# A change to a kernel

A Trainium2 kernel in raw Bass. Each change is traced through the code before it is run; then its result is given, and at the end why.

## The inputs

From the reference program:

~~~python
kernel_name = 'mk_conv_preact_d4_conv_nchw512_r2_067964'
~~~

The reference program's inputs, by name, type and shape:

~~~text
x: float32 [256, 256, 7, 7]
L0_conv_labels: int32 [256]
L0_conv_weight: float32 [42871, 256, 1, 1]
L0_conv_bias: float32 [42871]
L1_conv_w_qkv: float32 [768, 256, 1, 1]
L1_conv_w_dw: float32 [768, 1, 5, 5]
L1_conv_w_pw: float32 [768, 16, 1, 1]
L1_conv_w_proj: float32 [256, 512, 1, 1]
L1_conv_bn_gamma: float32 [256]
L1_conv_bn_beta: float32 [256]
L1_conv_bn_mean: float32 [256]
L1_conv_bn_var: float32 [256]
L2_conv_weight: float32 [1, 32, 1, 1]
L2_conv_bias: float32 [1, 32, 1, 1]
L2_conv_one: float32 [1, 32, 1]
L2_conv_zero: float32 [1, 32, 1]
L2_conv_theta: float32 [1, 2, 1, 1]
L2_conv_scale: float32 [1]
L3_conv_Wq: float32 [32, 256]
L3_conv_Wk: float32 [32, 256]
L3_conv_Wv: float32 [256, 256]
L3_conv_gamma: float32 [1]
~~~

## The kernel

This version passes the check below. Parts that the changes do not touch are left out, as marked.

~~~python
C = 256
HW = 7
S = HW * HW
NB = 16
YB = HW * NB
COLS = S * NB
HALF = COLS // 2
KT = C // 128
GS = 8
D = 16
MT = 6
TAPS = 5
PR = 2 * S
HC = 4
VC = 2 * D + 1
VO = 128 + 8
QKV = 3 * 128
NP = 64
QB_FILLS, SB_FILLS, DB_FILLS = 16, 4, 8
QB_CH, SB_CH, DB_CH = 6 * QB_FILLS, 6 * SB_FILLS, 3 * DB_FILLS
# ... lines 21 to 23 left out
def setup_phase(nc, bass, mybir, ins, W, n_classes):
# ... lines 25 to 29 left out
    with ctx:
        def sb(name, shape, dt=f32):
            return ctx.enter_context(nc.sbuf_tensor(name, shape, dt))
        def ps(name, shape):
            return ctx.enter_context(nc.psum_tensor(name, shape, f32))
        def sem(name):
            return ctx.enter_context(nc.semaphore(name))
# ... lines 37 to 40 left out
        earlier = sb("earlier", [128, KT, C])
# ... lines 42 to 59 left out
        loaded, labels_in = sem("loaded"), sem("labels_in")
        step = sem("step_v")
        ranked, found, turned = sem("ranked"), sem("found"), sem("turned")
        first_ok, place_ok, index_ok = sem("first_ok"), sem("place_ok"), sem("index_ok")
        gathered = sem("gathered")
        bn_rooted, bn_eps = sem("bn_rooted"), sem("bn_eps")
# ... lines 66 to 79 left out
        def _(sp):
            sp.dma_start(lab_row_i[:, :], ins["labels"].partition_broadcast(128)).then_inc(labels_in, 16)
            sp.dma_start(lab_col_i[:, :], ins["labels_by_row"]).then_inc(labels_in, 16)
# ... lines 83 to 86 left out
        def _(v):
# ... lines 88 to 99 left out
            link(v.tensor_tensor(same[:, :, :], same[:, :, :], earlier[:, :, :], ALU.mult))
            link(v.tensor_reduce(dups[:, :], same[:, :, :], AX.X, ALU.add))
# ... lines 102 to 104 left out
            for t in range(KT):
                v.tensor_scalar(place[:, t, :], iota[:, :], rank[:, t:t + 1], first[:, t:t + 1],
                                ALU.is_equal, ALU.mult).then_inc(place_ok, 1)
            v.wait_ge(found, 1)
            link(v.tensor_copy(uniq[:, :], p_uniq[:, :]))
            link(v.tensor_scalar(negative[:, :], uniq[:, :], 0.0, float(n_classes), ALU.is_lt, ALU.mult))
            link(v.tensor_tensor(wrapped[:, :], uniq[:, :], negative[:, :], ALU.add))
# ... lines 112 to 114 left out
            link(v.tensor_tensor(W["bn_scale"][:, :], bn_std[:, :], bn[:, 0, :], ALU.mult))
            link(v.tensor_tensor(bn_t[:, :], bn[:, 2, :], W["bn_scale"][:, :], ALU.mult))
            link(v.tensor_tensor(W["bn_shift"][:, :], bn[:, 1, :], bn_t[:, :], ALU.subtract))
            v.wait_ge(turned, 1)
            v.tensor_copy(W["w_sub"][:, :, :], p_w[:, :, :])
        @block.tensor
        def _(pe):
            pe.wait_ge(first_ok, 1)
            for u in range(KT):
                for t in range(KT):
                    mm = pe.matmul(p_rank[:, u:u + 1], greater[:, t, 128 * u:128 * u + 128],
                                   first[:, t:t + 1], start=(t == 0), stop=(t == KT - 1))
            mm.then_inc(ranked, 1)
            pe.wait_ge(place_ok, KT)
            for u in range(KT):
                for t in range(KT):
                    mm = pe.matmul(p_uniq[:, u:u + 1], place[:, t, 128 * u:128 * u + 128],
                                   lab_col[:, t:t + 1], start=(t == 0), stop=(t == KT - 1))
            mm.then_inc(found, 1)
            pe.wait_ge(gathered, 64)
            for u in range(KT):
                for t in range(KT):
                    mm = pe.transpose(p_w[:, t, 128 * u:128 * u + 128],
                                      rows[:, u, 128 * t:128 * t + 128], W["ident"][:, :])
            mm.then_inc(turned, 1)
        @block.gpsimd
        def _(pool):
            pool.wait_ge(loaded, 16 * len(loads))
            pool.tensor_scalar(bn_t[:, :], bn[:, 3, :], 1e-5, None, ALU.add).then_inc(bn_eps, 1)
            pool.memset(W["minus_half"][:, :], -0.5).then_inc(bn_eps, 1)
            pool.memset(W["plus_half"][:, :], 0.5)
            pool.wait_ge(bn_eps, 2)
            pool.tensor_tensor(bn_std[:, :], bn_t[:, :], W["minus_half"][:, 0:KT], ALU.pow).then_inc(bn_rooted, 1)
            pool.wait_ge(index_ok, 1)
            for u in range(KT):
                at = bass.IndirectOffsetOnAxis(ap=index[:, u:u + 1], axis=0)
                pool.indirect_dma_start(rows[:, u, :], None, ins["weight"], at).then_inc(gathered, 16)
                pool.indirect_dma_start(W["b_sub"][:, u:u + 1], None, ins["bias"], at).then_inc(gathered, 16)
            pool.wait_ge(gathered, 64)
def layer_one_phase(nc, bass, mybir, ins, W, dram, chunks):
    from contextlib import ExitStack
    f32 = mybir.dt.float32
# ... lines 157 to 161 left out
    with ctx:
        def sb(name, shape):
            return ctx.enter_context(nc.sbuf_tensor(name, shape, f32))
        def ps(name):
            return ctx.enter_context(nc.psum_tensor(name, [128, 512], f32))
        def sem(name):
            return ctx.enter_context(nc.semaphore(name))
        TW = KT * COLS
        half_a = sb("half_a", [128, 4 * TW])
        half_b = sb("half_b", [128, 2 * 8 * QKV])
# ... lines 172 to 178 stand in the diff
        qr = sb("qr", [128, 4, 2 * PR])
        kT = sb("kT", [PR, 2, 2, 128])
        vT = sb("vT", [PR, 2, 2, 2, HC, VC])
        vk = sb("vk", [128, 2, 2, 2, VO])
        rden = sb("rden", [128, 2, 8])
        den = sb("den", [128, 2, 8])
        oN = sb("oN", [128, 2, 2, 128])
        stat = sb("stat", [128, KT * NB])
# ... lines 187 to 196 stand in the diff
        z = [tiles(half_a[:, 2 * TW:3 * TW]), tiles(z_odd[:, :])]
        y = tiles(half_a[:, 3 * TW:4 * TW])
        raw = half_b[0:PR, :].rearrange("r (e w n) -> r e w n", e=2, w=8)
        ag = [tiles(half_a[:, 0:MT * COLS]), tiles(half_b[:, 0:MT * COLS])]
        x_in = [sem("x_in0"), sem("x_in1")]
        xb_in = [sem("xb_in0"), sem("xb_in1")]
        xb_st = [sem("xb_st0"), sem("xb_st1")]
        raw_st = [sem("raw_st0"), sem("raw_st1")]
        qd_in = [sem("qd_in0"), sem("qd_in1")]
# ... lines 206 to 214 stand in the diff
        vk_mm, vk_ev, out_mm, den_ok, rden_ok, on_ok = sem("vk_mm"), sem("vk_ev"), sem("out_mm"), sem("den_ok"), sem("rden_ok"), sem("on_ok")
        ot_mm, o_ev, xb_ok = sem("ot_mm"), sem("o_ev"), sem("xb_ok")
        dw_mm, dw_ev = sem("dw_mm"), sem("dw_ev")
        def by_image(ap):
            return ap.rearrange("p t (b s) -> p t b s", b=NB)
        def over_positions(ap):
            return ap.unsqueeze(3).to_broadcast([128, KT, NB, S])
        def wait(eng, s, count):
            if count > 0:
                eng.wait_ge(s, count)
        UN = 8
# ... lines 226 to 232 stand in the diff
            first, last = FILL_RANGE[F // FILLS]
            return first + (F % FILLS) * (last - first + 1) // FILLS
        fills = {}
        for F in range(2 * FILLS):
            fills.setdefault(step_of_fill(F), []).append(F)
# ... lines 238 to 256 stand in the diff
        for g in range(FIRST, LAST + 1):
            for slot in "abc":
                for what, k in PE_AT.get((g % UN, slot), ()):
                    n = chunk_for(g, what, k)
                    if n is not None:
                        turn[what, n, k] = len(turn)
        def pe_qkv(pe, g):
            c, e, w2 = g // UN, g % UN // 4, g % 4
            if g % UN == 0:
                pe.wait_ge(scaled, 2 * c + 2)
            for r in range(2):
                n, w = 2 * g + r, 2 * w2 + r
                wait(pe, raw_ev, n - 1)
                for t in range(KT):
                    mm = pe.matmul(p_qkv[r][0:PR, 0:QKV], z[c % 2][:, t, PR * w:PR * w + PR],
                                   W["w_qkv"][:, t, QKV * e:QKV * e + QKV], start=(t == 0), stop=(t == KT - 1))
                mm.then_inc(qkv_mm, 1)
# ... lines 274 to 282 stand in the diff
            if G == GA:
                pe.wait_ge(pw_in, 16)
# ... lines 285 to 292 stand in the diff
            for pr in range(2):
                w = 2 * w2 + pr
                for j in range(2):
                    m = 3 * e + 1 + j
                    mm = pe.matmul(p_qkv[G % 2][0:PR, 256 * pr + 128 * j:256 * pr + 128 * j + 128],
                                   ag[c % 2][:, m, PR * w:PR * w + PR], pwbd[:, m, :], start=True, stop=True)
            mm.then_inc(pw_mm, 1)
        def pe_vk(pe, G):
            if G < GA:
# ... lines 302 to 304 left out
            for pr in range(2):
                for c in range(HC):
                    mm = pe.matmul(p_vk[32 * c:32 * c + 32, 2 * VC * pr:2 * VC * pr + 2 * VC],
                                   kT[:, G % 2, pr, 32 * c:32 * c + 32], vT[:, G % 2, pr, :, c, :],
                                   start=True, stop=True)
            mm.then_inc(vk_mm, 1)
        def pe_out(pe, G):
            pe.wait_ge(vk_ev, 2 * (G + 1))
            pe.wait_ge(qr_ok, G + 1)
            wait(pe, on_ok, G)
            for pr in range(2):
                for i in range(2):
                    at = PR * pr + S * i
                    mm = pe.matmul(out_of[64 * i:64 * i + S, pr, 0:VO], qr[:, G % 4, at:at + S], vk[:, G % 2, pr, i, :],
                                   start=True, stop=True)
# ... lines 320 to 326 stand in the diff
        def pe_fill(pe, F):
            h, f = F // FILLS, F % FILLS
            qb = f // QB_FILLS
            QB, SB = F // QB_FILLS, F // SB_FILLS
# ... lines 331 to 362 stand in the diff
            for what, k in PE_AT.get((g % UN, slot), ()):
                n = chunk_for(g, what, k)
                if n is not None:
                    pe_group(pe, what, n, k)
        def pe_step(pe, g):
            def fill(slot):
# ... lines 369 to 380 stand in the diff
            fill(0)
            if 0 <= g - 3 < GT:
                pe_out(pe, g - 3)
            pe_slot(pe, g, "b")
            fill(1)
            if 0 <= g - 4 < GT:
# ... lines 387 to 389 left out
        def v_k(v, G):
            e, w2 = G % UN // 4, G % 4
            v.wait_ge(raw_ev, 2 * G + 2)
            wait(v, vk_mm, G - 1)
            v.tensor_scalar(kT[:, G % 2, :, :], raw[:, e, 2 * w2:2 * w2 + 2, 128:256], 0.0, None, ALU.max).then_inc(k_ok, 1)
        def v_vk(v, G):
# ... lines 396 to 398 left out
            src = p_vk[:, 0:4 * VC].rearrange("p (k n) -> p k n", k=4)
            v.tensor_tensor(dst[:, :, 0:128].rearrange("p k (c n) -> p k c n", c=HC),
                            src[:, :, 0:2 * D].unsqueeze(2).to_broadcast([128, 4, HC, 2 * D]),
                            W["mask_vo"][:, 0:128].rearrange("p (c n) -> p c n", c=HC).unsqueeze(1).to_broadcast([128, 4, HC, 2 * D]),
                            ALU.mult).then_inc(vk_ev, 1)
            v.tensor_tensor(dst[:, :, 128:VO], src[:, :, 2 * D:VC].to_broadcast([128, 4, 8]),
                            W["mask_vo"][:, 128:VO].unsqueeze(1).to_broadcast([128, 4, 8]),
                            ALU.mult).then_inc(vk_ev, 1)
        def v_norm_out(v, G):
            v.wait_ge(out_mm, G + 1)
            v.tensor_scalar(den[:, :, :], out_of[:, :, 128:VO], 1e-15, None, ALU.add).then_inc(den_ok, 1)
            v.wait_ge(den_ok, G + 1)
            v.reciprocal(rden[:, :, :], den[:, :, :]).then_inc(rden_ok, 1)
            v.wait_ge(rden_ok, G + 1)
            wait(v, ot_mm, G - 1)
# ... lines 414 to 419 stand in the diff
                    v.wait_ge(x_in[n % 2], 16 * (n // 2 + 1))
                    if n > 0:
                        v.wait_ge(pg_mm, turn["stat", n - 1, 3] + 1)
                else:
                    v.wait_ge(pg_read, turn["l0", n, 3] + 1)
# ... lines 425 to 431 stand in the diff
                v.tensor_tensor(by_image(dst), by_image(xa[n % 2]), over_positions(mean[:, :, :]),
                                ALU.subtract).then_inc(centred, 1)
            elif what == "square_sum":
                v.wait_ge(squared, 2 * n + k + 1)
                src = z[n % 2] if k == 0 else y
# ... lines 437 to 446 stand in the diff
                v.tensor_tensor(by_image(dst), by_image(dst), over_positions(rstd[:, :, :]),
                                ALU.mult).then_inc(scaled, 1)
            elif what == "l0":
# ... lines 450 to 456 stand in the diff
                v.wait_ge(pg_mm, turn["proj", n, k] + 1)
                if k == 0:
                    if n < chunks:
                        v.wait_ge(xb_ok, 2 * (n + 1))
# ... lines 461 to 467 stand in the diff
                n = chunk_for(g, what, k)
                if n is not None:
                    v_group(v, what, n, k)
        def v_step(v, g):
            if 0 <= g - 1 < GA:
                v_k(v, g - 1)
            v_slot(v, g, "a")
            if 0 <= g - 2 < GT:
                v_vk(v, g - 2)
            v_slot(v, g, "b")
            if 0 <= g - 3 < GT:
                v_norm_out(v, g - 3)
            v_slot(v, g, "c")
        def a_raw(a, g):
            e, w2 = g % UN // 4, g % 4
            for r in range(2):
                n, w = 2 * g + r, 2 * w2 + r
                a.wait_ge(qkv_mm, n + 1)
                if w == 0:
                    wait(a, raw_st[e], 16 * (g // UN))
                    wait(a, k_ok, g - 4)
                    wait(a, q_mm, g - 4)
                a.activation(raw[:, e, w, :], p_qkv[r][0:PR, 0:QKV], ACT.Copy).then_inc(raw_ev, 1)
        def a_v(a, G, src):
            wait(a, vk_mm, G - 1)
            for i in range(2):
                a.activation(vT[:, G % 2, :, i, :, 0:2 * D], src.rearrange("r q (c n) -> r q c n", c=HC), ACT.Copy,
                             scale=W["image_of"][:, i:i + 1]).then_inc(v_ok, 1)
        def a_kv_of_agg(a, G):
            a.wait_ge(pw_mm, G - GA + 1)
            src = p_qkv[G % 2][0:PR, :].rearrange("r (q n) -> r q n", q=2)
            wait(a, vk_mm, G - 1)
            a.activation(kT[:, G % 2, :, :], src[:, :, 0:128], ACT.Relu)
            a_v(a, G, src[:, :, 128:256])
# ... lines 502 to 508 stand in the diff
            if F % DB_FILLS == 0:
                wait(a, agg_st[DB % 2], 32 * (DB // 2))
            at = 3 * (F % DB_FILLS)
            a.activation(agg_out[:, DB % 2, at:at + 3, :].rearrange("p s n -> p (s n)"), p_dw[:, 0:3 * PR],
                         ACT.Copy).then_inc(dw_ev, 1)
        def a_out(a, G):
            P, e, w2 = G // UN, G % UN // 4, G % 4
            a.wait_ge(ot_mm, G + 1)
            if G % UN == 0 and P >= 2:
                a.wait_ge(pg_mm, turn["proj", P - 2, 3] + 1)
            a.activation(o[:, P % 2, e, 2 * PR * w2:2 * PR * w2 + 2 * PR].rearrange("p (r i s) -> p r i s", r=2, i=2),
                         turned_of[:, :, 0:128].rearrange("p r (i s) -> p r i s", i=2)[:, :, :, 0:S],
                         ACT.Copy).then_inc(o_ev, 1)
        def a_square(a, n, k):
            a.wait_ge(centred, 2 * n + k + 1)
            if k == 0:
                wait(a, qkv_mm, 16 * (n - 1))
                a.activation(z[n % 2], y, ACT.Square).then_inc(squared, 1)
# ... lines 527 to 532 stand in the diff
            for m in range(KT):
                a.activation(xb[:, P % 2, m, :], xa[P % 2][:, m, :], ACT.Identity,
                             bias=W["bn_shift"][:, m:m + 1]).then_inc(xb_ok, 1)
        def a_step(a, g):
            c, u = g // UN, g % UN
            def fill(slot):
# ... lines 539 to 565 stand in the diff
        def sp_store_raw(sp, c, e):
            sp.wait_ge(raw_ev, 16 * c + 8 * e + 8)
            h, w0 = c // (chunks // 2), UN * (c % (chunks // 2))
            sp.dma_start(qt[h][:, w0:w0 + UN, QKV * e:QKV * e + QKV], raw[:, e, :, :]).then_inc(raw_st[e], 16)
        def sp_load_part(sp, P):
            sp.wait_ge(xb_st[P % 2], 16 * (P // 2))
            sp.dma_start(xb[:, P % 2, :, :], xpart[P - chunks]).then_inc(xb_in[P % 2], 16)
        def sp_store_part(sp, P):
            sp.wait_ge(pg_read, turn["proj", P, 3] + 1)
            dst = xpart[P] if P < chunks else x2_out[P - chunks]
            sp.dma_start(dst, xb[:, P % 2, :, :]).then_inc(xb_st[P % 2], 16)
        def sp_load_qd(sp, QB):
            per = FILLS // QB_FILLS
            h, qb = QB // per, QB % per
            if qb == 0:
                for e in range(2):
                    sp.wait_ge(raw_st[e], 16 * (chunks // 2) * (h + 1))
            wait(sp, dw_mm, QB_FILLS * (QB - 1))
            sp.dma_start(qd[:, QB % 2, :, :], qt[h][:, :, QB_CH * qb:QB_CH * qb + QB_CH]).then_inc(qd_in[QB % 2], 16)
# ... lines 585 to 591 stand in the diff
            sp.wait_ge(dw_ev, DB_FILLS * (DB + 1))
            for cp in range(2):
                at = DB_CH * (2 * db + cp)
                sp.dma_start(agg[h][:, at:at + DB_CH, :],
                             agg_out[NP * cp:NP * cp + NP, DB % 2, :, :]).then_inc(agg_st[DB % 2], 16)
        def sp_load_agg(sp, c):
            h, w0 = c // (chunks // 2), UN * (c % (chunks // 2))
# ... lines 599 to 601 left out
            if c == 0:
                sp.wait_ge(raw_ev, 2 * (GA - UN) + 2)
                sp.wait_ge(xb_ok, 2 * chunks)
            elif c == 1:
                sp.wait_ge(qr_ok, GA)
                sp.wait_ge(k_ok, GA)
                for e in range(2):
                    sp.wait_ge(raw_st[e], 16 * chunks)
            else:
                sp.wait_ge(pw_mm, UN * (c - 1))
            for m in range(MT):
                sp.dma_start(ag[c % 2][:, m, :].rearrange("p (w n) -> p w n", w=UN),
                             agg[h][w0:w0 + UN, 128 * m:128 * m + 128, :].rearrange("w p n -> p w n")
                             ).then_inc(ag_in[c % 2], 16)
        def sp_step(sp, g):
            c, u = g // UN, g % UN
            if g % 4 == 0 and 4 <= g <= GA:
                sp_store_raw(sp, (g - 4) // UN, (g - 4) // 4 % 2)
            if u == 0 and 0 <= c - 2 < NP2:
                sp_store_part(sp, c - 2)
            if u == 2 and chunks <= c < NP2:
                sp_load_part(sp, c)
            if u == 3 and 0 <= c and c + 2 < chunks:
                sp_load_x(sp, c + 2)
            if g == GA - 3:
                sp_load_agg(sp, 0)
            if u == 1 and 1 <= c - chunks + 1 < chunks:
                sp_load_agg(sp, c - chunks + 1)
            for F in fills.get(g, ()):
                if F % SB_FILLS == 0 and F // SB_FILLS + 1 < 2 * FILLS // SB_FILLS and F > 0:
                    sp_load_tw(sp, F // SB_FILLS + 1)
                QB = F // QB_FILLS + 1
                if F % QB_FILLS == 0 and F > 0 and QB < 2 * FILLS // QB_FILLS and QB % (FILLS // QB_FILLS) > 1:
                    sp_load_qd(sp, QB)
            for h in range(2):
                if g == (h + 1) * GA // 2 + 1:
                    for QB in range(2):
                        sp_load_qd(sp, h * FILLS // QB_FILLS + QB)
            for F in fills.get(g - 1, ()):
                if F % DB_FILLS == DB_FILLS - 1:
                    sp_store_agg(sp, F // DB_FILLS)
        block = ctx.enter_context(nc.Block())
        @block.sync
        def _(sp):
# ... lines 646 to 651 stand in the diff
                sp_step(sp, g)
            for b in range(2):
                sp.wait_ge(xb_st[b], 16 * chunks)
        @block.tensor
        def _(pe):
            pe.wait_ge(ones_ok, 5)
            for g in range(FIRST, LAST + 1):
                pe_step(pe, g)
        @block.vector
        def _(v):
            for n in range(2):
                for pr in range(2):
                    v.tensor_copy(vT[:, n, pr, :, :, 2 * D:VC].rearrange("p i c o -> p i (c o)"),
                                  W["image_of"][:, :].unsqueeze(2).to_broadcast([PR, 2, HC])).then_inc(ones_ok, 1)
            v.memset(p_out[:, :], 1.0).then_inc(ones_ok, 1)
            v.wait_ge(ones_ok, 5)
            for g in range(FIRST, LAST + 1):
                v_step(v, g)
        @block.scalar
        def _(a):
            for g in range(FIRST, LAST + 1):
# ... lines 673 to 684 stand in the diff
    ALU = mybir.AluOpType
    ACT = mybir.ActivationFunctionType
    AX = mybir.AxisListType
    ctx = ExitStack()
    G = C // GS
    GR = 2 * G
    BH = NB // 2
    with ctx:
        def sb(name, shape):
            return ctx.enter_context(nc.sbuf_tensor(name, shape, f32))
        def ps(name, shape):
            return ctx.enter_context(nc.psum_tensor(name, shape, f32))
        def sem(name):
            return ctx.enter_context(nc.semaphore(name))
# ... lines 699 to 703 left out
        def scaled(it, k):
# ... lines 705 to 710 left out
        stat = [sb("stat2", [128, KT * NB]), sb("stat3", [128, KT * NB])]
        mean = [sb("mean2", [128, KT, NB]), sb("mean3", [128, KT, NB])]
        var = [sb("var2", [128, KT * NB]), sb("var3", [128, KT * NB])]
        rstd = [sb("rstd2", [128, KT, NB]), sb("rstd3", [128, KT, NB])]
# ... lines 715 to 718 left out
        hot_exact = ctx.enter_context(nc.sbuf_tensor("hot_exact", [GR, HALF], mybir.dt.bfloat16))
        spread_exact = ctx.enter_context(nc.sbuf_tensor("spread_exact", [GR, KT, 128], mybir.dt.bfloat16))
        countdown = sb("countdown", [GR, HALF])
        ruler = sb("ruler", [GR, HW * BH])
        s_sb = sb("s_sb", [GR, HALF])
        hot = sb("hot", [GR, HALF])
# ... lines 725 to 729 left out
        dist = sb("dist", [GR, 2, HW * BH])
        dist2 = sb("dist2", [GR, 2, HW * BH])
        gauss = sb("gauss", [GR, 2, HW * BH])
        dsum = sb("dsum", [GR, HALF])
        gap_sim = sb("gap_sim", [GR, HALF])
        sim = sb("sim", [GR, HALF])
        simsq = sb("simsq", [GR, HALF])
        gate = sb("gate", [GR, HALF])
# ... lines 738 to 743 left out
        qv = sb("qv", [128, KT, NB])
        gapc = sb("gapc", [128, KT * NB])
        gapm = sb("gapm", [128, KT, NB])
# ... lines 747 to 752 left out
        hh = sb("hh", [PR, 8, C])
# ... lines 754 to 759 left out
        p_wide = ps("p_wide", [128, 2, 512])
        p_group = ps("p_group", [128, 2, 512])
# ... lines 762 to 770 left out
        sems = {name: sem("p2_" + name) for name in names}
        def done(ins_, name):
            return ins_.then_inc(sems[name], 1)
        def wait(eng, name, count):
            if not isinstance(count, int) or count > 0:
                eng.wait_ge(sems[name], count)
# ... lines 777 to 805 left out
        def v_centre(v, it, k):
            wait(v, f"mean{k + 2}", it + 1)
# ... lines 808 to 824 left out
        def v_scale(v, it, k):
            wait(v, f"rstd{k + 2}", it + 1)
# ... lines 827 to 851 left out
        def v_dist(v, it):
            v_then(v, it, v.tensor_scalar(idx[:, :], last[:, :], -1.0, float(S), ALU.mult, ALU.add), "idx")
            for r in range(1, HW):
# ... lines 855 to 859 left out
                wait(v, "row", (HW - 1) * it + r)
# ... lines 861 to 968 left out
        def pe_stat(pe, it, k, n):
            wait(pe, f"sum{k + 2}", 2 * it + n + 1)
            if n == 1:
                wait(pe, f"mean{k + 2}", it + 1)
            else:
                wait(pe, f"var{k + 2}", it)
# ... lines 975 to 980 left out
        def pe_group_sum(pe, src, name):
            for t in range(KT):
                for i in range(2):
                    mm = pe.matmul(p_group[G * i:G * i + G, 0, 0:HALF], sel[:, t, :], by_half(src[:, t, :])[:, i],
                                   start=(t == 0), stop=(t == KT - 1))
            done(mm, name)
        def pe_spread(pe, sel_rows, src, t, name):
            for i in range(2):
                mm = pe.matmul(p_rows[t][:, i, 0:HALF], sel_rows[G * i:G * i + G, t, :],
# ... lines 990 to 1014 left out
        def pe_fg(pe, it):
            wait(pe, "z3", it + 1)
            wait(pe, "x4_ok", 2 * it - 1)
            for t in range(KT):
                for h in range(2):
                    mm = pe.matmul(p_a[2 * G * h:2 * G * h + 2 * G, 0, 0:HALF], W["wqk"][:, t, :],
                                   z3[it % 2][:, t, HALF * h:HALF * h + HALF], start=(t == 0), stop=(t == KT - 1))
            done(mm, "fg_mm")
        def pe_scores(pe, it):
            wait(pe, "fg_ev", 4 * it + 4)
            for h in range(2):
                for q in range(4):
                    f, g = (two_images(t[:, :], 4 * h + q) for t in (f_sb, g_sb))
                    mm = pe.matmul(p_a[0:PR, h, PR * q:PR * q + PR], g, f, start=True, stop=True)
                done(mm, "score_mm")
        def pe_hh(pe, it, n):
# ... lines 1031 to 1035 left out
            for q in range(2):
                for t in range(KT):
                    mm = pe.matmul(p_b[0:PR, n % 2, C * q:C * q + C], two_images(z3[it % 2][:, t, :], 2 * n + q),
                                   W["wv"][:, t, :], start=(t == 0), stop=(t == KT - 1))
                done(mm, "hh_mm")
        def pe_turn(pe, it):
            wait(pe, "probs", it + 1)
            for h in range(2):
                wait(pe, "hh_ev", 4 * it + 3 + h)
                for q in range(4):
                    mm = pe.transpose(p_b[0:PR, h, PR * q:PR * q + PR], sc[:, h, q, :], W["ident"][0:PR, 0:PR])
                done(mm, "bt_mm")
        def pe_out(pe, it, m):
            for h in range(2):
# ... lines 1050 to 1052 left out
                for q in range(4):
                    mm = pe.matmul((p_a, p_b)[m][:, h, PR * q:PR * q + PR],
# ... lines 1055 to 1085 left out
        def a_square(a, it, k):
            wait(a, f"centred{k + 2}", it + 1)
            done(a.activation(sq[k][:, :, :], zc[k][:, :, :], ACT.Square), f"squared{k + 2}")
# ... lines 1089 to 1091 left out
        def a_gap(a, it):
            wait(a, "gap_mm", it + 1)
            done(a.activation(gap_sim[:, :], p_group[0:GR, 0, 0:HALF], ACT.Copy,
                              scale=W["g_par"][:, 2:3]), "gap_ev")
# ... lines 1096 to 1149 left out
        def g_root(g, it, k):
            wait(g, f"var{k + 2}", it + 1)
# ... lines 1152 to 1155 left out
            done(g.tensor_tensor(rstd[k][:, :, :].rearrange("p t b -> p (t b)"), var[k][:, :], W["minus_half"][:, :],
                                 ALU.pow), f"rstd{k + 2}")
# ... lines 1158 to 1199 left out
        def _(sp):
# ... lines 1201 to 1203 left out
            sp.wait_ge(sems["stored"], 16 * chunks)
# ... lines 1205 to 1229 left out
def program(nc, ins, out, chunks, n_classes):
# ... lines 1231 to 1233 left out
    f32 = mybir.dt.float32
    x2 = nc.dram_tensor("x2_scratch", (chunks, 128, KT, COLS), f32, kind="Internal").ap()
    xpart = nc.dram_tensor("x1_scratch", (chunks, 128, KT, COLS), f32, kind="Internal").ap()
    qt = nc.dram_tensor("qkv_scratch", (2, PR, NP, 3 * C), f32, kind="Internal").ap()
    agg = nc.dram_tensor("agg_scratch", (2, NP, 3 * C, PR), f32, kind="Internal").ap()
    ctx = ExitStack()
    with ctx:
        W = {}
        for name, shape in (
            ("w_qkv", [128, KT, 3 * C]), ("w_proj", [128, 4, C]), ("wv", [128, KT, C]), ("wqk", [128, KT, 64]),
            ("w_sub", [128, KT, C]), ("b_sub", [128, KT]), ("mask8", [128, 128]), ("mask_vo", [128, VO]),
            ("ident", [128, 128]), ("image_of", [PR, 2]), ("bn_scale", [128, KT]), ("bn_shift", [128, KT]),
            ("g_par", [64, 4]), ("theta", [64, 3]), ("gamma", [128, 1]),
            ("minus_half", [128, KT * NB]), ("plus_half", [64, NB // 2]),
        ):
            W[name] = ctx.enter_context(nc.sbuf_tensor(name, shape, f32))
        setup_phase(nc, bass, mybir, ins, W, n_classes)
        layer_one_phase(nc, bass, mybir, ins, W, (qt, agg, xpart, x2), chunks)
        gate_and_attention_phase(nc, bass, mybir, W, x2, out, ins, chunks)
def constants():
    import numpy as np
    f = np.float32
    p = np.arange(128)
    pair_image = np.arange(PR) // S
    i = np.arange(COLS) // S % 2
    xs, ys = np.divmod(np.arange(S), HW)
    g = np.arange(32)
    return {
        "c_mask8": (p[:, None] // GS == p[None] // GS).astype(f),
        "c_mask_vo": np.concatenate([p[:, None] // D == p[None] // D, p[:, None] // D == np.arange(8)[None]], 1).astype(f),
        "c_ident": np.eye(128, dtype=f),
        "c_image_of": (pair_image[:, None] == np.arange(2)[None]).astype(f),
        "c_earlier": (np.arange(C)[None, None] < (128 * np.arange(KT)[None, :, None] + p[:, None, None])).astype(f),
        "c_iota": np.broadcast_to(np.arange(C, dtype=f), (128, C)).copy(),
        "c_sel": (16 * np.arange(KT)[None, :, None] + p[:, None, None] // GS == g[None, None]).astype(f),
        "c_spread": (16 * np.arange(KT)[None, :, None] + p[None, None] // GS == np.tile(g, 2)[:, None, None]).astype(f),
        "c_countdown": np.broadcast_to((S - (ys * HW + xs)).astype(f)[None, None, :], (64, NB // 2, S)).reshape(64, HALF).copy(),
        "c_ruler": np.broadcast_to(np.arange(HW, dtype=f)[None, None, :], (64, NB // 2, HW)).reshape(64, -1).copy(),
        "c_pair_g": ((i[None] == np.arange(2)[:, None]) * -BIG).astype(f),
        "c_pair_f": (i[None] != np.arange(2)[:, None]).astype(f),
    }
def kernel(x, L0_conv_labels, L0_conv_weight, L0_conv_bias, L1_conv_w_qkv, L1_conv_w_dw, L1_conv_w_pw,
# ... lines 1276 to 1279 left out
    import numpy as np
# ... lines 1281 to 1283 left out
    x = np.asarray(x)
    chunks = x.shape[0] // NB
    n_classes = L0_conv_weight.shape[0]
    def contiguous(a):
        return np.ascontiguousarray(a)
    def heads(a):
        a = np.asarray(a)
        r = a.reshape((2, 8, 3, D) + a.shape[1:])
        return np.moveaxis(r, 2, 1)
    wq = np.asarray(L1_conv_w_qkv).reshape(3 * C, C)
    w_qkv = heads(wq).reshape(3 * C, KT, 128).transpose(2, 1, 0)
    w_pw = heads(np.asarray(L1_conv_w_pw).reshape(3 * C, D)).reshape(MT, 8, D, D)
    pwbd = np.zeros((8, D, MT, 8, D), np.float32)
# ... lines 1297 to 1310 stand in the diff
    arrays = {
# ... lines 1312 to 1318 stand in the diff
            L1_conv_bn_gamma, L1_conv_bn_beta, L1_conv_bn_mean, L1_conv_bn_var)]).transpose(2, 0, 1)),
        "g_par": contiguous(np.tile(np.stack([np.asarray(a).reshape(32) for a in (
            L2_conv_weight, L2_conv_bias, L2_conv_one, L2_conv_zero)], 1), (2, 1))),
        "theta": np.concatenate([np.asarray(L2_conv_theta).reshape(2), np.asarray(L2_conv_scale).reshape(1)]),
        "gamma": np.asarray(L3_conv_gamma).reshape(1),
# ... lines 1324 to 1326 left out
    ins = {n: nc.dram_tensor("in_" + n, a.shape, mybir.dt.from_np(a.dtype), kind="ExternalInput").ap()
           for n, a in arrays.items()}
    out = nc.dram_tensor("out", (chunks, 128, KT, COLS), mybir.dt.float32, kind="ExternalOutput").ap()
    program(nc, ins, out, chunks, n_classes)
    r = run_bass_kernel_spmd(nc, [{"in_" + n: a for n, a in arrays.items()}], core_ids=[0])
    got = r.results[0]["out"].reshape(chunks, 128, KT, NB, HW, HW)
    return contiguous(got.transpose(0, 3, 2, 1, 5, 4).reshape(x.shape))
~~~

## The check

Each version is built for the chip and then run in the instruction-level simulator with its race detector on. The run must end, and the outputs must be finite and agree with the reference within bounds. A version can fail by a data race, a semaphore race, a deadlock, NaN or inf, wrong values, a read of memory that it has not written, or a refusal by the build. The simulator fills memory that was never written with NaN and refuses most reads of bytes that still belong to an earlier tile. The race detector takes semaphore waits and drains, with what follows from them, as order. Queue order serves between TensorE's matmuls and transposes, except in the row-tile case below; on another engine it does not order a compute instruction's write after an earlier compute instruction's read, whatever the distance. It also counts as data races, when nothing orders them, two engines on one PSUM bank and 32-partition quadrant, reads included; two matmuls from different row tiles of one tiling mode into one bank and quadrant; and two Pool instructions in which different Q7 cores both read or both write the same 16 partitions, the cores being counted from each operand's start partition. A wait on an engine's compute instruction covers its earlier compute instructions. Most reads of SBUF or PSUM bytes last written under another tensor's name are refused, padding included.

## Change 1, to the kernel above

~~~diff
--- before.py
+++ after.py
@@ -172,7 +172,7 @@
         z_odd = sb("z_odd", [128, TW])
         xb = sb("xb", [128, 2, KT, COLS])
         qd = sb("qd", [PR, 2, NP, QB_CH])
-        tw = sb("tw", [PR, 2, SB_CH, PR])
+        tw = sb("tw", [PR, 2, 2, SB_CH, S])
         agg_out = sb("agg_out", [128, 2, DB_CH, PR])
         pwbd = sb("pwbd", [128, MT, 128])
         o = sb("o", [128, 2, 2, COLS])
@@ -187,10 +187,14 @@
         mean = sb("mean", [128, KT, NB])
         var = sb("var", [128, KT * NB])
         rstd = sb("rstd", [128, KT, NB])
+        std = sb("std", [128, KT * NB])
+        root = sb("root", [128, KT * NB])
+        error = sb("error", [128, KT * NB])
         p_qkv = [ps("p_qkv0"), ps("p_qkv1")]
-        p_q, p_vk, p_out, p_ot, p_g, p_dw = ps("p_q"), ps("p_vk"), ps("p_out"), ps("p_ot"), ps("p_g"), ps("p_dw")
+        p_turn, p_vk, p_out, p_dw = ps("p_turn"), ps("p_vk"), ps("p_out"), ps("p_dw")
+        p_g = [ps("p_g0"), ps("p_g1")]
         out_of = p_out[:, :].rearrange("p (r n) -> p r n", r=2)
-        turned_of = p_ot[:, :].rearrange("p (r n) -> p r n", r=2)
+        turned_of = p_turn[:, :].rearrange("p (r n) -> p r n", r=2)
         def tiles(ap):
             return ap.rearrange("p (t n) -> p t n", n=COLS)
         xa = [tiles(half_a[:, 0:TW]), tiles(half_a[:, TW:2 * TW])]
@@ -206,9 +210,10 @@
         tw_in = [sem("tw_in0"), sem("tw_in1")]
         agg_st = [sem("agg_st0"), sem("agg_st1")]
         ag_in = [sem("ag_in0"), sem("ag_in1")]
-        pw_in, ones_ok = sem("pw_in"), sem("ones_ok")
+        pw_in, ones_ok, blank_ok = sem("pw_in"), sem("ones_ok"), sem("blank_ok")
         summed, mean_ok, centred, squared = sem("summed"), sem("mean_ok"), sem("centred"), sem("squared")
         rstd_ok, scaled = sem("rstd_ok"), sem("scaled")
+        std_ok, guess_ok, error_ok = sem("std_ok"), sem("guess_ok"), sem("error_ok")
         pg_mm, pg_read = sem("pg_mm"), sem("pg_read")
         qkv_mm, raw_ev, q_mm, qr_ok, pw_mm = sem("qkv_mm"), sem("raw_ev"), sem("q_mm"), sem("qr_ok"), sem("pw_mm")
         k_ok, v_ok = sem("k_ok"), sem("v_ok")
@@ -226,7 +231,7 @@
         GA = UN * chunks
         GT = 2 * GA
         NP2 = 2 * chunks
-        FIRST, LAST = -UN - 2, GT + UN
+        FIRST, LAST = -UN - 1, GT + UN
         FILLS = 3 * C // 6
         FILL_RANGE = ((GA // 2 + 4, GA - 6), (GA + 5, GA + 48))
         def step_of_fill(F):
@@ -238,19 +243,19 @@
         def fill_in(g, slot):
             mine = fills.get(g, [])
             return mine[slot] if slot < len(mine) else None
-        PE_AT = {(1, "a"): [("stat", 1)], (2, "b"): [("l0", 0)], (2, "c"): [("l0", 1)], (3, "a"): [("l0", 2)],
-                 (3, "b"): [("l0", 3)], (4, "a"): [("stat", 2)], (4, "c"): [("proj", 0)], (5, "b"): [("stat", 3)],
-                 (5, "c"): [("proj", 1)], (6, "a"): [("proj", 2)], (6, "c"): [("proj", 3)], (7, "a"): [("stat", 0)]}
-        V_AT = {(0, "c"): [("square_sum", 0)], (1, "b"): [("var", 0)], (2, "a"): [("scale", 0)],
-                (2, "c"): [("l0", 0)], (3, "a"): [("l0", 1)], (3, "b"): [("l0", 2)], (3, "c"): [("l0", 3), ("sum", 1)],
-                (4, "a"): [("centre", 1)], (5, "a"): [("proj", 0)], (5, "b"): [("square_sum", 1)],
-                (5, "c"): [("var", 1)], (6, "a"): [("proj", 1)], (6, "b"): [("proj", 2)], (6, "c"): [("sum", 0)],
-                (7, "a"): [("proj", 3), ("scale", 1)], (7, "c"): [("centre", 0)]}
+        PE_AT = {(1, "b"): [("stat", 1)], (2, "c"): [("l0", 0)], (3, "a"): [("l0", 1)], (3, "b"): [("l0", 2)],
+                 (3, "c"): [("l0", 3)], (4, "b"): [("stat", 2)], (5, "a"): [("proj", 0)], (5, "c"): [("proj", 1)],
+                 (6, "a"): [("stat", 3)], (6, "b"): [("proj", 2)], (7, "a"): [("proj", 3)], (7, "c"): [("stat", 0)]}
+        V_AT = {(0, "a"): [("centre", 0)], (1, "a"): [("square_sum", 0)], (1, "c"): [("var", 0)], (2, "b"): [("scale", 0)],
+                (3, "a"): [("l0", 0)], (3, "b"): [("l0", 1)], (3, "c"): [("l0", 2)], (4, "a"): [("l0", 3), ("sum", 1)],
+                (4, "c"): [("centre", 1)], (5, "b"): [("proj", 0)], (5, "c"): [("square_sum", 1)],
+                (6, "a"): [("proj", 1)], (6, "b"): [("var", 1)], (6, "c"): [("proj", 2)],
+                (7, "a"): [("scale", 1)], (7, "b"): [("proj", 3), ("sum", 0)]}
         def chunk_for(g, what, k):
             c, u = g // UN, g % UN
             if what == "proj":
                 return c - 1 if 0 <= c - 1 < NP2 else None
-            ahead = (what, k) in (("sum", 0), ("stat", 0), ("centre", 0)) and u >= 6
+            ahead = (what, k) in (("sum", 0), ("stat", 0))
             n = c + 2 if ahead else c + 1
             return n if 0 <= n < chunks else None
         turn = {}
@@ -274,9 +279,9 @@
         def pe_q_turn(pe, G):
             e, w2 = G % UN // 4, G % 4
             pe.wait_ge(raw_ev, 2 * G + 2)
-            wait(pe, qr_ok, G)
+            wait(pe, o_ev, G - 3)
             for pr in range(2):
-                mm = pe.transpose(p_q[:, PR * pr:PR * pr + PR], raw[:, e, 2 * w2 + pr, 0:128], W["ident"][0:PR, 0:PR])
+                mm = pe.transpose(p_turn[:, PR * pr:PR * pr + PR], raw[:, e, 2 * w2 + pr, 0:128], W["ident"][0:PR, 0:PR])
             mm.then_inc(q_mm, 1)
         def pe_pointwise(pe, G):
             c, e, w2 = (G - GA) // UN, G % UN // 4, G % 4
@@ -285,8 +290,8 @@
                 pe.wait_ge(raw_ev, 2 * GA)
             if G % UN == 0:
                 pe.wait_ge(ag_in[c % 2], 16 * MT * (c // 2 + 1))
-            pe.wait_ge(qr_ok, G)
-            pe.matmul(p_q[:, 0:2 * PR], pwbd[:, 3 * e, :], ag[c % 2][:, 3 * e, 2 * PR * w2:2 * PR * w2 + 2 * PR],
+            pe.wait_ge(o_ev, G - 3)
+            pe.matmul(p_turn[:, 0:2 * PR], pwbd[:, 3 * e, :], ag[c % 2][:, 3 * e, 2 * PR * w2:2 * PR * w2 + 2 * PR],
                       start=True, stop=True).then_inc(q_mm, 1)
             if G >= GA + 2:
                 pe.wait_ge(v_ok, 2 * (G - 1))
@@ -320,7 +325,7 @@
             mm.then_inc(out_mm, 1)
         def pe_out_turn(pe, G):
             pe.wait_ge(on_ok, G + 1)
-            wait(pe, o_ev, G)
+            pe.wait_ge(qr_ok, min(G + 4, GT))
             for pr in range(2):
                 mm = pe.transpose(turned_of[:, pr, 0:128], oN[:, G % 2, pr, :], W["ident"][:, :])
             mm.then_inc(ot_mm, 1)
@@ -331,32 +336,33 @@
             if F % QB_FILLS == 0:
                 pe.wait_ge(qd_in[QB % 2], 16 * (QB // 2 + 1))
             if F % SB_FILLS == 0:
-                pe.wait_ge(tw_in[SB % 2], 16 * (SB // 2 + 1))
+                pe.wait_ge(tw_in[SB % 2], 64 * (SB // 2 + 1))
             wait(pe, dw_ev, F)
             for s in range(3):
                 for cp in range(2):
                     ch = DB_CH * 2 * (f // DB_FILLS) + DB_CH * cp + 3 * (f % DB_FILLS) + s
                     mm = pe.matmul(p_dw[NP * cp:NP * cp + NP, PR * s:PR * s + PR], qd[:, QB % 2, :, ch - QB_CH * qb],
-                                   tw[:, SB % 2, 6 * (F % SB_FILLS) + 2 * s + cp, :], start=True, stop=True)
+                                   tw[:, SB % 2, :, 6 * (F % SB_FILLS) + 2 * s + cp, :], start=True, stop=True)
             mm.then_inc(dw_mm, 1)
         def pe_group(pe, what, n, k):
             i = turn[what, n, k]
-            wait(pe, pg_read, i)
+            bank = p_g[i % 2]
+            wait(pe, pg_read, i - 1)
             if what == "stat":
                 pe.wait_ge(summed, 4 * n + k + 1)
-                mm = pe.matmul(p_g[:, 0:KT * NB], W["mask8"][:, :], stat[:, :], start=True, stop=True)
+                mm = pe.matmul(bank[:, 0:KT * NB], W["mask8"][:, :], stat[:, :], start=True, stop=True)
             elif what == "l0":
                 m, h = k // 2, k % 2
                 pe.wait_ge(scaled, 2 * n + 1)
                 for t in range(KT):
-                    mm = pe.matmul(p_g[:, 0:HALF], W["w_sub"][:, t, 128 * m:128 * m + 128],
+                    mm = pe.matmul(bank[:, 0:HALF], W["w_sub"][:, t, 128 * m:128 * m + 128],
                                    y[:, t, HALF * h:HALF * h + HALF], start=(t == 0), stop=(t == KT - 1))
             else:
                 m, h = k // 2, k % 2
                 pe.wait_ge(o_ev, UN * (n + 1))
                 q0 = 0 if n < chunks else 2
                 for e in range(2):
-                    mm = pe.matmul(p_g[:, 0:HALF], W["w_proj"][:, q0 + e, 128 * m:128 * m + 128],
+                    mm = pe.matmul(bank[:, 0:HALF], W["w_proj"][:, q0 + e, 128 * m:128 * m + 128],
                                    o[:, n % 2, e, HALF * h:HALF * h + HALF], start=(e == 0), stop=(e == 1))
             mm.then_inc(pg_mm, 1)
         def pe_slot(pe, g, slot):
@@ -369,12 +375,12 @@
                 F = fill_in(g, slot)
                 if F is not None:
                     pe_fill(pe, F)
-            if 0 <= g < GA:
-                pe_qkv(pe, g)
             if 0 <= g - 1 < GA:
                 pe_q_turn(pe, g - 1)
             elif GA <= g - 1 < GT:
                 pe_pointwise(pe, g - 1)
+            if 0 <= g < GA:
+                pe_qkv(pe, g)
             pe_slot(pe, g, "a")
             if 0 <= g - 2 < GT:
                 pe_vk(pe, g - 2)
@@ -414,6 +420,8 @@
             v.tensor_tensor(oN[:, G % 2, :, :].rearrange("p r (h d) -> p r h d", h=8),
                             out_of[:, :, 0:128].rearrange("p r (h d) -> p r h d", h=8),
                             rden[:, :, :].unsqueeze(3).to_broadcast([128, 2, 8, D]), ALU.mult).then_inc(on_ok, 1)
+        def group(key):
+            return p_g[turn[key] % 2]
         def v_group(v, what, n, k):
             if what == "sum":
                 if k == 0:
@@ -425,7 +433,7 @@
                 v.tensor_reduce(stat[:, :], by_image(xa[n % 2]), AX.X, ALU.add).then_inc(summed, 1)
             elif what == "centre":
                 v.wait_ge(pg_mm, turn["stat", n, 2 * k] + 1)
-                v.tensor_scalar(mean[:, :, :].rearrange("p t b -> p (t b)"), p_g[:, 0:KT * NB],
+                v.tensor_scalar(mean[:, :, :].rearrange("p t b -> p (t b)"), group(("stat", n, 2 * k))[:, 0:KT * NB],
                                 1.0 / (GS * S), None, ALU.mult).then_inc(pg_read, 1)
                 v.wait_ge(pg_read, turn["stat", n, 2 * k] + 1)
                 dst = y if k == 0 else z[n % 2]
@@ -437,10 +445,20 @@
                 v.tensor_reduce(stat[:, :], by_image(src), AX.X, ALU.add).then_inc(summed, 1)
             elif what == "var":
                 v.wait_ge(pg_mm, turn["stat", n, 2 * k + 1] + 1)
-                v.tensor_scalar(var[:, :], p_g[:, 0:KT * NB], 1.0 / (GS * S), 1e-5,
+                v.tensor_scalar(var[:, :], group(("stat", n, 2 * k + 1))[:, 0:KT * NB], 1.0 / (GS * S), 1e-5,
                                 ALU.mult, ALU.add).then_inc(pg_read, 1)
             elif what == "scale":
-                v.wait_ge(rstd_ok, 2 * n + k + 1)
+                at = 2 * n + k
+                flat = rstd[:, :, :].rearrange("p t b -> p (t b)")
+                v.wait_ge(std_ok, at + 1)
+                v.reciprocal(root[:, :], std[:, :]).then_inc(guess_ok, 1)
+                v.wait_ge(guess_ok, at + 1)
+                v.tensor_tensor(error[:, :], root[:, :], var[:, :], ALU.mult).then_inc(error_ok, 1)
+                v.wait_ge(error_ok, 2 * at + 1)
+                v.scalar_tensor_tensor(error[:, :], error[:, :], -0.5, root[:, :], ALU.mult, ALU.mult).then_inc(error_ok, 1)
+                v.wait_ge(error_ok, 2 * at + 2)
+                v.scalar_tensor_tensor(flat, error[:, :], 1.5, root[:, :], ALU.add, ALU.mult).then_inc(rstd_ok, 1)
+                v.wait_ge(rstd_ok, at + 1)
                 if k == 1:
                     v.wait_ge(squared, 2 * n + 2)
                 dst = y if k == 0 else z[n % 2]
@@ -450,7 +468,7 @@
                 m, h = k // 2, k % 2
                 v.wait_ge(pg_mm, turn["l0", n, k] + 1)
                 cols = xa[n % 2][:, m, HALF * h:HALF * h + HALF]
-                v.scalar_tensor_tensor(cols, p_g[:, 0:HALF], W["b_sub"][:, m:m + 1], cols,
+                v.scalar_tensor_tensor(cols, group(("l0", n, k))[:, 0:HALF], W["b_sub"][:, m:m + 1], cols,
                                        ALU.add, ALU.add).then_inc(pg_read, 1)
             else:
                 m, h = k // 2, k % 2
@@ -461,7 +479,7 @@
                     else:
                         v.wait_ge(xb_in[n % 2], 16 * ((n - chunks) // 2 + 1))
                 cols = xb[:, n % 2, m, HALF * h:HALF * h + HALF]
-                v.scalar_tensor_tensor(cols, p_g[:, 0:HALF], W["bn_scale"][:, m:m + 1], cols,
+                v.scalar_tensor_tensor(cols, group(("proj", n, k))[:, 0:HALF], W["bn_scale"][:, m:m + 1], cols,
                                        ALU.mult, ALU.add).then_inc(pg_read, 1)
         def v_slot(v, g, slot):
             for what, k in V_AT.get((g % UN, slot), ()):
@@ -502,7 +520,7 @@
         def a_q(a, G):
             a.wait_ge(q_mm, G + 1)
             wait(a, out_mm, G - 3)
-            a.activation(qr[:, G % 4, :], p_q[:, 0:2 * PR], ACT.Relu).then_inc(qr_ok, 1)
+            a.activation(qr[:, G % 4, :], p_turn[:, 0:2 * PR], ACT.Relu).then_inc(qr_ok, 1)
         def a_fill(a, F):
             DB = F // DB_FILLS
             a.wait_ge(dw_mm, F + 1)
@@ -527,6 +545,11 @@
             else:
                 a.wait_ge(pg_mm, turn["l0", n, 3] + 1)
                 a.activation(y, z[n % 2], ACT.Square).then_inc(squared, 1)
+        def a_root(a, n, k):
+            at = 2 * n + k
+            a.wait_ge(pg_read, turn["stat", n, 2 * k + 1] + 1)
+            wait(a, guess_ok, at)
+            a.activation(std[:, :], var[:, :], ACT.Sqrt).then_inc(std_ok, 1)
         def a_residual(a, P):
             a.wait_ge(pg_read, turn["l0", P, 3] + 1)
             wait(a, xb_st[P % 2], 16 * (P // 2))
@@ -539,27 +562,29 @@
                 F = fill_in(g, slot)
                 if F is not None:
                     a_fill(a, F)
+            G = g - 1
+            if 0 <= G < GT:
+                a_q(a, G)
             if 0 <= g < GA:
                 a_raw(a, g)
             if u == 0 and 0 <= c + 1 < chunks:
                 a_square(a, c + 1, 0)
-            G = g - 1
+            if u == 5 and 0 <= c + 1 < chunks:
+                a_square(a, c + 1, 1)
             if 0 <= G < GA:
                 a.wait_ge(raw_ev, 2 * G + 2)
                 a_v(a, G, raw[:, G % UN // 4, 2 * (G % 4):2 * (G % 4) + 2, 256:384])
-                a_q(a, G)
             elif GA <= G < GT:
-                a_q(a, G)
                 a_kv_of_agg(a, G)
             fill(0)
             fill(1)
             if 0 <= g - 4 < GT:
                 a_out(a, g - 4)
-            if u == 4 and 0 <= c + 1 < chunks:
-                a_square(a, c + 1, 1)
             fill(2)
             if u == 2 and 0 <= c < chunks:
                 a_residual(a, c)
+            if u in (1, 6) and 0 <= c + 1 < chunks:
+                a_root(a, c + 1, u // 6)
         def sp_load_x(sp, n):
             wait(sp, xb_ok, 2 * (n - 1))
             sp.dma_start(xa[n % 2], ins["x"][n]).then_inc(x_in[n % 2], 16)
@@ -585,7 +610,10 @@
         def sp_load_tw(sp, SB):
             sb_ = SB % (FILLS // SB_FILLS)
             wait(sp, dw_mm, SB_FILLS * (SB - 1))
-            sp.dma_start(tw[:, SB % 2, :, :], ins["w_toep"][:, SB_CH * sb_:SB_CH * sb_ + SB_CH, :]).then_inc(tw_in[SB % 2], 16)
+            for i in range(2):
+                for p0, p1 in ((0, S - 1), (S - 1, S)):
+                    sp.dma_start(tw[S * i + p0:S * i + p1, SB % 2, i, :, :],
+                                 ins["w_toep"][p0:p1, SB_CH * sb_:SB_CH * sb_ + SB_CH, :]).then_inc(tw_in[SB % 2], 16)
         def sp_store_agg(sp, DB):
             per = FILLS // DB_FILLS
             h, db = DB // per, DB % per
@@ -646,6 +674,7 @@
             for n in range(2):
                 sp.dma_start(xa[n], ins["x"][n]).then_inc(x_in[n], 16)
             sp.dma_start(pwbd[:, :, :], ins["w_pw"]).then_inc(pw_in, 16)
+            sp.wait_ge(blank_ok, 1)
             for SB in range(2):
                 sp_load_tw(sp, SB)
             for g in range(FIRST, LAST + 1):
@@ -673,12 +702,7 @@
                 a_step(a, g)
         @block.gpsimd
         def _(g):
-            for n in range(chunks):
-                for k in range(2):
-                    g.wait_ge(pg_read, turn["stat", n, 2 * k + 1] + 1)
-                    wait(g, scaled, 2 * n + k)
-                    g.tensor_tensor(rstd[:, :, :].rearrange("p t b -> p (t b)"), var[:, :], W["minus_half"][:, :],
-                                    ALU.pow).then_inc(rstd_ok, 1)
+            g.memset(tw[:, :, :, :, :], 0.0).then_inc(blank_ok, 1)
 def gate_and_attention_phase(nc, bass, mybir, W, x2, out, ins, chunks):
     from contextlib import ExitStack
     f32 = mybir.dt.float32
@@ -1297,14 +1321,13 @@
     for hd in range(8):
         pwbd[hd, :, :, hd, :] = w_pw[:, hd].transpose(2, 0, 1)
     w_dw = heads(np.asarray(L1_conv_w_dw).reshape(3 * C, TAPS, TAPS)).reshape(3 * C, TAPS, TAPS)
-    toep = np.zeros((2, HW, HW, 3 * C, 2, HW, HW), np.float32)
+    toep = np.zeros((HW, HW, 3 * C, HW, HW), np.float32)
     f, slot, cp = np.ogrid[0:C // 2, 0:3, 0:2]
     order = (2 * DB_CH * (f // DB_FILLS) + DB_CH * cp + 3 * (f % DB_FILLS) + slot).reshape(-1)
     for x0, y0, x1, y1 in itertools.product(range(HW), repeat=4):
         dx, dy = x0 - x1 + TAPS // 2, y0 - y1 + TAPS // 2
         if 0 <= dx < TAPS and 0 <= dy < TAPS:
-            for i in range(2):
-                toep[i, x0, y0, :, i, x1, y1] = w_dw[order, dy, dx]
+            toep[x0, y0, :, x1, y1] = w_dw[order, dy, dx]
     w_proj = np.asarray(L1_conv_w_proj).reshape(C, 4, 128).transpose(2, 1, 0)
     wv = np.asarray(L3_conv_Wv).T.reshape(KT, 128, C).transpose(1, 0, 2)
     wqk = np.concatenate([np.asarray(L3_conv_Wq), np.asarray(L3_conv_Wk)], 0).T.reshape(KT, 128, 64).transpose(1, 0, 2)
@@ -1312,7 +1335,7 @@
         "x": contiguous(x.reshape(chunks, NB, KT, 128, HW, HW).transpose(0, 3, 2, 1, 5, 4).reshape(chunks, 128, KT, COLS)),
         "labels": np.asarray(L0_conv_labels), "weight": np.asarray(L0_conv_weight).reshape(n_classes, C),
         "bias": np.asarray(L0_conv_bias).reshape(n_classes, 1),
-        "w_qkv": contiguous(w_qkv), "w_pw": pwbd.reshape(128, MT, 128), "w_toep": toep.reshape(PR, 3 * C, PR), "w_proj": contiguous(w_proj),
+        "w_qkv": contiguous(w_qkv), "w_pw": pwbd.reshape(128, MT, 128), "w_toep": toep.reshape(S, 3 * C, S), "w_proj": contiguous(w_proj),
         "wv": contiguous(wv), "wqk": contiguous(wqk),
         "labels_by_row": contiguous(np.asarray(L0_conv_labels).reshape(KT, 128).T),
         "bn": contiguous(np.stack([np.asarray(a).reshape(KT, 128) for a in (
~~~

### Trace

1. Hunks in order:
- `tw` becomes `[PR, 2, 2, SB_CH, S]`.
- `std`, `root`, `error` are added.
- `p_q` and `p_ot` merge into `p_turn`, and `p_g` becomes two banks.
- Semaphores `blank_ok`, `std_ok`, `guess_ok`, `error_ok` are added.
- `FIRST` moves to -UN-1; `PE_AT`, `V_AT` and the `ahead` rule of `chunk_for` change.
- `pe_q_turn` and `pe_pointwise` wait on `o_ev` instead of `qr_ok`; `pe_out_turn` waits on `qr_ok` instead of `o_ev`.
- `pe_fill` waits for 64 and reads the new `tw`.
- `pe_group` alternates banks and waits for `i - 1`.
- `pe_q_turn` moves before `pe_qkv`.
- `v_group` reads through `group(...)`, and "scale" computes the inverse root on Vector.
- `a_q` reads `p_turn`; `a_root` is new; `a_step` is reordered.
- `sp_load_tw` issues four DMAs after `blank_ok`.
- Pool now only zeroes `tw`; the host table shrinks.

2. Space. `tw` held 2·24·98 = 4704 elements per partition and now holds 2·2·24·49 = 4704. The three new tensors add 3·32·4 = 384 bytes. PSUM holds p_qkv (2), p_turn, p_vk, p_out, p_dw and p_g (2), which is eight banks of 2 KiB, exactly full.

3. Are the zero blocks of `tw` ordered before PE reads them? Pool's memset increments `blank_ok`, SP runs `sp.wait_ge(blank_ok, 1)` before the first load, and PE waits on `tw_in`. The four DMAs write rows 49i..49i+47 and 49i+48 of block i only, so the other block stays zero. Each load adds 64, matching `64 * (SB // 2 + 1)`. Load SB+2 waits for `dw_mm` 4(SB+1), so all fills of SB are over and had seen the earlier 64. The counts on one semaphore cannot mix. The rhs is [98, 2, 49], or 98 columns, into `PR * s`. This holds.

4. Do Vector reads follow PE group order, now that `p_g` alternates? From u=1, PE runs stat1, l0 0..3, stat2, proj0, proj1, stat3, proj2, proj3, stat0. Vector runs var0 (1c), l0 at 3a, 3b, 3c and 4a, centre1 (4c), proj0 (5b), proj1 (6a), var1 (6b), proj2 (6c), proj3 (7b), centre0 (next 0a). The sequences agree. `wait(pe, pg_read, i - 1)` means group i-2 has been read, which is the previous user of that bank. The first step g = -9 has u=7, c=-2, so "sum" 0 and "stat" 0 give n=0; centre at g=-8 gives c+1=0. This closes.

5. The inverse root. `a_root` waits for `pg_read` of the var group, then for `guess_ok` at, so `std` has been read before it is overwritten. Vector waits on `std_ok`, takes the reciprocal, then waits `guess_ok`, `error_ok` 2at+1, 2at+2 and `rstd_ok`, each before its consumer. The formula is r·(1.5 − 0.5·r²·var), one Newton step. Is `rstd` overwritten while the earlier scaling still reads it? From k=0 to k=1, PE's l0 waits on `scaled` and Vector waits on l0's `pg_mm`. From k=1 to the next chunk, `pe_qkv` waits `scaled` 2c+2, then `raw_ev` follows, and `v_k(8c)` at step 8c+1 waits on it before slot 2b. The Trainium skill says a same-engine read-after-write needs a semaphore, and every such pair here has one.

6. Can the exchange of waits around `p_turn` deadlock? At step g PE issues the turn of G=g-1, needing `o_ev` g-4, which is `a_out(g-5)` in Scalar's step g-1. `pe_out_turn(g-4)` needs `qr_ok` g, which is `a_q(g-1)`, now first in Scalar's step g. No cycle appears. `a_square` k=1 at u=5 needs centre1 from 4c, and `a_root` at u=1 and u=6 needs var from 1c and 6b, all earlier in the flow.

7. Is `p_turn` protected on every trip? Its writers are the q turn, or `pe_pointwise` from G = GA on (columns 0:196 in both), and the out turn (0:128 and 256:384); its readers are `a_q` and `a_out`. Middle trip, g=100: turn 99 waits `o_ev` 96, so `a_out(95)` has read the out turn of step 99. Then out turn 96 waits `qr_ok` 100, so `a_q(99)` has read. The out turn no longer names `o_ev`, but the earlier turn wait in the same step gave it `o_ev` 96, which is what `wait(pe, o_ev, G)` demanded. First trips: at g=4, turn 3 has no positive count and out turn 0 waits `qr_ok` 4; there is no earlier out turn. Fine.

8. The last trips. The turn runs only while `g - 1 < GT`. At g=GT, `pe_pointwise(GT-1)` waits `o_ev` GT-4, and out turn GT-4 then writes `p_turn`. At g=GT+1 neither `pe_q_turn` nor `pe_pointwise` runs, yet `0 <= g - 4 < GT` still holds, so `pe_out_turn(GT-3)` is issued. Its waits are `on_ok` GT-2 and `qr_ok` min(GT+1, GT) = GT. It overwrites the columns that `a_out(GT-4)` reads, for which `o_ev` GT-3 would be needed.

9. Does anything else supply that order?
- `qr_ok` GT comes from `a_q(GT-1)`, which stands first in Scalar's step GT, ahead of `a_out(GT-4)`; it does not cover a later instruction.
- `a_kv_of_agg(GT-1)`, whose `v_ok` increments may reach PE, also precedes `a_out(GT-4)` in that step.
- `on_ok` GT-2 comes from `v_norm_out(GT-3)`, which waits `out_mm` and `ot_mm` GT-4, both PE counts.
- `pe_out(GT-2)` waits `vk_ev`, `qr_ok` and `on_ok`.
- No group reaches PE at u=1 there: stat needs n < chunks. The last projections wait `o_ev` GT only from g=GT+5.
- The fills end at GA+48; with many chunks that is far earlier, and with few, `dw_ev` is incremented before the out read or belongs to earlier trips.

The waits at the head of `pe_vk` and `v_vk` are left out; the diff does not touch them, and nothing printed there concerns `o_ev`. So `a_out(GT-4)`, which reads p_turn, and the transpose of GT-3, which writes it, are unordered. Trips GT+2 and GT+3 repeat this for GT-2 and GT-1.

10. Is the conflict real for the detector? Both touch all 128 partitions of one bank, overlapping columns included, on Scalar and TensorE. The PSUM page says two engines in one bank and quadrant must be separated by a semaphore. It does not depend on data, and the clock order is missing on every schedule.

11. Weighing. `tw`, the `p_g` alternation, the Newton chain and the merged bank's steady state hold. The drain of the pipeline does not: the removed `wait(pe, o_ev, G)` was covered only while the turn ran. The forecast is a data race on `p_turn` between the out transpose and Scalar's evacuation in the last three steps.

Verdict before the run: it fails with a data race (chance of passing: 7 in 100).

### Result

The version failed with a data race.

~~~text
PsumBankConflict: PSUM bank conflict (core 0): PE WRITE(p_turn) and the earlier Activation READ(p_turn) both use PSUM bank 2, partitions 0-31, and nothing orders them: the earlier instruction is Activation instruction #1757 and engine PE is only synchronized with Activation instructions through #1756.
Prior Instruction I-19732 : ACT Activation wait:S[ot_mm]>=253 out=[dt.float32@o_set+2352:[[3136, 128], [1, 196]]] in=[dt.float32@p_turn_set:[[512, 128], [256, 2], [64, 2], [1, 49]], 0, 1, 0] func=ActivationFunctionType.Copy  update:S[o_ev]++1
Current Instruction I-11436 :  PE Matmult wait:S[qr_ok]>=256 out=[dt.float32@p_turn_set:[[512, 128], [1, 128]]] in=[dt.float32@ident_set:[[128, 128], [1, 128]], dt.float32@oN_set+256:[[512, 128], [1, 128]]] start_tensor_calc=True stop_tensor_calc=True is_transpose=True tile_size=(128, 128) tile_position=(0, 0) 
~~~

## Trying a fix

Step 8 found this. With GT = 256, the Activation waiting for `ot_mm` 253 is `a_out(252)`; the PE transpose waiting for `qr_ok` 256, reading `oN_set+256`, is `pe_out_turn(253)`. The diff removed `wait(pe, o_ev, G)`; it returns, also serving 254 and 255.

~~~diff
--- before.py
+++ after.py
@@ -326,4 +326,5 @@
         def pe_out_turn(pe, G):
             pe.wait_ge(on_ok, G + 1)
+            wait(pe, o_ev, G)
             pe.wait_ge(qr_ok, min(G + 4, GT))
             for pr in range(2):
~~~

Out turn 253 now waits for `o_ev` 253, which `a_out(252)` gives; 254 and 255 follow likewise. In earlier trips the wait asks only for what the turn in the same step already obtained. `a_out(G - 1)` needs out turn G-1, which PE issued earlier, so no cycle arises. No space or count changes. A fault in the final projections or wrong values could still be hidden, but the printed group order agrees there, so passing is likely. Chance of passing: 91 in 100.

The patched version passed the check.

The run confirms that the restored `wait(pe, o_ev, G)` removes the reported race and that nothing hidden fails behind it; the patched version was not run on a chip. It cures the fault: the last three out turns now wait for Scalar's read. It takes back one removed line, while `p_turn` stays merged. Limiting the wait to those three trips would also serve.

## Why change 1 failed

The rule is in the message and in the Trainium skill's page "PSUM — Partial Sum Buffer": accesses by two engines to one bank and quadrant must be ordered, as by a semaphore. Before the change `pe_out_turn` had its own bank, `p_ot`, and its own `o_ev` wait. By that page an overlap on a chip raises PSUM_COLLISION and mostly gives the reader wrong data. A transpose that comes before the read also replaces data not yet read. No run on a chip is shown.

The trace in hindsight. Step 8 decided it: at g = GT+1 "neither `pe_q_turn` nor `pe_pointwise` runs", while the out turn is still issued. One clause of step 9 is false, that with few chunks "`dw_ev` is incremented before the out read or belongs to earlier trips": `fill(2)` follows `a_out` in Scalar's step. It decides nothing here, since with GT = 256 the fills end by GA + 48 = 176.

Step 9 could not read the left-out lines of `pe_vk` and `v_vk`; the message settles them, since PE is synchronized with Scalar only through the instruction before the read.

Step 7 did not test turns 1 to 3 against `a_q`. Printed lines close that: `raw_ev` 2G+2 comes from `a_raw(G)`, which follows `a_q(G-1)` on Scalar. The `tw`, `p_g` and Newton parts stand in the patched version.

To carry over. When a wait is dropped because another instruction's wait in the same pipeline step implies it, check every trip in which that other instruction does not run, such as the drain trips, where it has already stopped.
